# A change to a kernel

A Trainium2 kernel in raw Bass for eight cores. Each change is traced through the code before it is run; then its result is given, and at the end why.

## The inputs

From the reference program:

~~~python
kernel_name = 'mk_seq_preln_d1_jaxref_1024_893905'
def setup_inputs(seed: int = 0):
    np.random.seed(seed)
    _w = jnp.asarray
    def _L0_attn_setup():
        import jax, jax.numpy as jnp
        import numpy as np
        DIM = 1024
        EXPAND = 2
        INNER = DIM * EXPAND
        B = 4
        S = 2048
        EPS = 1e-06
        def _linear_params(key, fan_in, fan_out):
            kw, kb = jax.random.split(key)
            bound = 1.0 / np.sqrt(fan_in)
            w = jax.random.uniform(kw, (fan_out, fan_in), jnp.float32, -bound, bound)
            b = jax.random.uniform(kb, (fan_out,), jnp.float32, -bound, bound)
            return (w, b)
        key = jax.random.key(seed)
        ks = jax.random.split(key, 8)
        x = jax.random.normal(ks[0], (B, S, DIM), jnp.float32)
        in_w, in_b = _linear_params(ks[1], DIM, INNER)
        gate_w, gate_b = _linear_params(ks[2], DIM, INNER)
        b_w, b_b = _linear_params(ks[3], INNER, INNER)
        c_w, c_b = _linear_params(ks[4], INNER, INNER)
        d_w, d_b = _linear_params(ks[5], INNER, INNER)
        out_w, out_b = _linear_params(ks[6], INNER, DIM)
        a_log = jnp.zeros((INNER,), jnp.float32)
        norm_w = jnp.ones((DIM,), jnp.float32)
        return {'x': x, 'norm_w': norm_w, 'in_w': in_w, 'in_b': in_b, 'gate_w': gate_w, 'gate_b': gate_b, 'b_w': b_w, 'b_b': b_b, 'c_w': c_w, 'c_b': c_b, 'd_w': d_w, 'd_b': d_b, 'out_w': out_w, 'out_b': out_b, 'a_log': a_log}
    _L0_attn_in = _L0_attn_setup()
    def _L0_ffn_setup():
        import jax, jax.numpy as jnp
        import numpy as np
        DIM = 1024
        HIDDEN = 3072
        SCALE = 1.0 / 127.0
        def _dequant(w_int, dtype):
            return w_int.astype(dtype) * jnp.asarray(SCALE, dtype)
        key = jax.random.key(seed)
        k_x, k_g, k_u, k_d = jax.random.split(key, 4)
        x = jax.random.normal(k_x, (4, 2048, DIM), dtype=jnp.float32)
        w_gate = jax.random.randint(k_g, (HIDDEN, DIM), -127, 128, dtype=jnp.int32)
        w_up = jax.random.randint(k_u, (HIDDEN, DIM), -127, 128, dtype=jnp.int32)
        w_down = jax.random.randint(k_d, (DIM, HIDDEN), -127, 128, dtype=jnp.int32)
        return {'x': x, 'w_gate': w_gate, 'w_up': w_up, 'w_down': w_down}
    _L0_ffn_in = _L0_ffn_setup()
    _d = {
        "L0_attn_x": _L0_attn_in["x"],
        "L0_attn_norm_w": _L0_attn_in["norm_w"],
        "L0_attn_in_w": _L0_attn_in["in_w"],
        "L0_attn_in_b": _L0_attn_in["in_b"],
        "L0_attn_gate_w": _L0_attn_in["gate_w"],
        "L0_attn_gate_b": _L0_attn_in["gate_b"],
        "L0_attn_b_w": _L0_attn_in["b_w"],
        "L0_attn_b_b": _L0_attn_in["b_b"],
        "L0_attn_c_w": _L0_attn_in["c_w"],
        "L0_attn_c_b": _L0_attn_in["c_b"],
        "L0_attn_d_w": _L0_attn_in["d_w"],
        "L0_attn_d_b": _L0_attn_in["d_b"],
        "L0_attn_out_w": _L0_attn_in["out_w"],
        "L0_attn_out_b": _L0_attn_in["out_b"],
        "L0_attn_a_log": _L0_attn_in["a_log"],
        "L0_ffn_w_gate": _L0_ffn_in["w_gate"],
        "L0_ffn_w_up": _L0_ffn_in["w_up"],
        "L0_ffn_w_down": _L0_ffn_in["w_down"],
    }
    _x0 = _d["L0_attn_x"]
    _d["L0_attn_x"] = jax.random.normal(jax.random.fold_in(jax.random.key(seed), 1), (8, 4096, 1024), dtype=_x0.dtype)
    del _x0
    return _d
~~~

## The kernel

This version passes the check below. Parts that the changes do not touch are left out, as marked.

~~~python
import contextlib
import numpy as np
import concourse.bass as bass
import concourse.mybir as mybir
from concourse.bass_utils import run_bass_kernel_spmd
F32 = mybir.dt.float32
BF16 = mybir.dt.bfloat16
I32 = mybir.dt.int32
AF = mybir.ActivationFunctionType
ALU = mybir.AluOpType
P = 128
DM = 1024
INNER = 2048
HID = 3072
DK = DM // P
IK = INNER // P
HK = HID // P
L = 512
FFS = 1.0 / 127.0
EPS_LN = 1e-5
EPS_RMS = 1e-6
# ... lines 22 to 32 stand in the diff
    toks = NC * L
    nc = bass.Bass("TRN2", target_bir_lowering=False)
    d_x = nc.dram_tensor("x", [DM, toks], F32, kind="ExternalInput").ap()
    d_y = nc.dram_tensor("y", [DM, toks], F32, kind="ExternalOutput").ap()
    d_bias = nc.dram_tensor("bias", [P, 96], F32, kind="ExternalInput").ap()
    d_nw = nc.dram_tensor("nw", [P, DK], F32, kind="ExternalInput").ap()
    d_ob = nc.dram_tensor("ob", [P, DK], F32, kind="ExternalInput").ap()
    dw_d1 = nc.dram_tensor("dw_d1", [IK // 2, P, 2 * 4 * P], F32, kind="ExternalInput").ap()
    dw_d = nc.dram_tensor("dw_d", [IK - 4, P, UNIT], F32, kind="ExternalInput").ap()
    dw_ok = nc.dram_tensor("dw_ok", [IK // 2, P, 2 * DM], F32, kind="ExternalInput").ap()
    dw_o = nc.dram_tensor("dw_o", [DK, P, UNIT], F32, kind="ExternalInput").ap()
    dw_a = nc.dram_tensor("dw_a", [16, P, UNIT], F32, kind="ExternalInput").ap()
    dw_b = nc.dram_tensor("dw_b", [32, P, UNIT], F32, kind="ExternalInput").ap()
# ... lines 46 to 52 stand in the diff
    with contextlib.ExitStack() as ctx:
        e = ctx.enter_context
        def sb(name, shape, dt=F32):
            return e(nc.sbuf_tensor(name, shape, dt))
        def sem(name):
            return e(nc.semaphore(name))
        s_bias = sb("s_bias", [P, 96])
        s_a = sb("s_a", [P, IK])
        s_h = sb("s_h", [P, IK])
        s_nw = sb("s_nw", [P, DK])
# ... lines 63 to 66 left out
        s_x = sb("s_x", [P, 3, DK, L])
        s_xn = sb("s_xn", [P, 2, DK, L], BF16)
        s_u = sb("s_u", [P, 2 * IK * L], BF16)
        s_y = sb("s_y", [P, 2 * IK * L], BF16)
        s_mean = sb("s_mean", [P, L])
        s_r = sb("s_r", [P, L])
        s_rr = sb("s_rr", [P, L])
        s_t = sb("s_t", [P, L])
        s_sum = sb("s_sum", [P, L])
        s_sqs = sb("s_sqs", [P, L])
# ... lines 77 to 83 stand in the diff
        pb = [e(nc.psum_tensor(f"pb{i}", [P, 512], F32)) for i in range(8)]
        u_v = s_u[:].rearrange("p (s k t) -> p s k t", s=2, k=IK)
        y_v = s_y[:].rearrange("p (s k t) -> p s k t", s=2, k=IK)
# ... lines 87 to 92 stand in the diff
        m_x = [sem(f"m_x{f}") for f in range(DK)]
# ... lines 94 to 99 stand in the diff
        m_w = [sem(f"m_w{i}") for i in range(NS)]
        m_cf = [sem(f"m_cf{i}") for i in range(6)]
        m_cn = [sem(f"m_cn{i}") for i in range(3)]
        m_so = sem("m_so")
        p_fold = sem("p_fold")
# ... lines 105 to 110 stand in the diff
        p_st = sem("p_st")
        v_init = sem("v_init")
# ... lines 113 to 115 left out
        v_fd = sem("v_fd")
# ... lines 117 to 121 left out
        v_sr1 = sem("v_sr1")
        v_xn = sem("v_xn")
# ... lines 124 to 129 stand in the diff
        v_sub2 = sem("v_sub2")
        v_xn2 = sem("v_xn2")
# ... lines 132 to 137 left out
        a_sh = sem("a_sh")
        a_hi = sem("a_hi")
        a_r = sem("a_r")
# ... lines 141 to 167 stand in the diff
            return c if c < 2 else 4 * (c // 2) + c % 2
        def norm_2(c):
            return 4 * (c // 2) + 2 + c % 2
        def cast_val(n):
            return 16 * (n // NS + (1 if n % NS >= 4 else 0))
        def pe_program(t):
            def wait_bank(n, i):
                n -= 3
                if n < 0:
                    return
                if n < FOLD_G:
                    t.wait_ge(a_fold, 2 * n + i + 1)
                    return
# ... lines 181 to 192 stand in the diff
                        t.wait_ge(v_x2, 8 * c + 2 * (r - 24) + i + 1)
            def wait_unit(n):
                if n < CAST_U:
                    t.wait_ge(m_d[n % NS], cast_val(n))
                else:
                    first = CAST_U + (n - CAST_U) % NS
                    t.wait_ge(m_w[n % NS], 16 * ((n - first) // NS + 1))
            def stats(q):
                t.wait_ge(v_lo, 2 * q + 2)
                if q >= 1:
                    t.wait_ge(v_mo, 4 * q)
# ... lines 204 to 209 stand in the diff
                    for i in range(8):
                        mm = t.matmul(pb[i][:], d1_v[:, k, P * (i // 2):P * (i // 2) + P],
                                      o_v[:, k, 512 * (i % 2):512 * (i % 2) + 512],
                                      start=k == 0, stop=k == IK - 1)
                        if k == IK - 1:
                            mm.then_inc(p_fold, 1)
            for it in range(4, IK):
                wait_unit(it)
                for h in range(2):
                    wait_bank(it, h)
                    for k in range(IK):
                        mm = t.matmul(bank(it, h)[:], s_w[:, it % NS, k], o_v[:, k, 512 * h:512 * h + 512],
                                      start=k == 0, stop=k == IK - 1)
                    mm.then_inc(p_fold, 1)
# ... lines 224 to 229 left out
                elif it == 14:
                    t.wait_ge(v_mo, 8)
                    t.wait_ge(v_ob, 1)
                    for j in range(DK):
                        for k in range(IK):
                            mm = t.matmul(pb[7][:, 2 * j:2 * j + 2], o_v[:, k, P * j:P * j + P], s_db[:, k],
                                          start=k == 0, stop=k == IK - 1)
                    mm.then_inc(p_ob, 1)
            for p in range(NP):
                for j in range(IK):
                    n = unit_a(p, j)
                    wait_unit(n)
                    for s in range(2):
                        c, b = 2 * p + s, pair_a(p, j, s)
                        for i in range(2):
                            wait_bank(b, i)
                            for k in range(DK):
                                if j == 0 and i == 0:
                                    t.wait_ge(v_xn, 8 * c + k + 1)
# ... lines 249 to 267 stand in the diff
                        b, i = pair_o(c, j), j % 2
# ... lines 269 to 271 left out
                        for k in range(IK):
                            t.matmul(bank(b, i)[:], s_w[:, n % NS, k], u_v[:, s, k],
                                     start=k == 0, stop=False)
# ... lines 275 to 281 stand in the diff
                        mm.then_inc(p_o, 1)
                        if s == 1 and j == 1:
                            stats(norm_2(c - 1))
                for s in range(2):
                    c = 2 * p + s
                    for jh in range(HK):
                        n, b = unit_f(c, jh), pair_f(c, jh)
                        wait_unit(n)
                        for i in range(2):
                            wait_bank(b, i)
                            for k in range(DK):
                                if jh == 0 and i == 0:
                                    t.wait_ge(v_xn2, 8 * c + k + 1)
                                mm = t.matmul(bank(b, i)[:], s_w[:, n % NS, 8 * i + k], s_xn[:, s, k],
                                              start=k == 0, stop=k == DK - 1)
                            mm.then_inc(p_f, 1)
# ... lines 298 to 301 left out
                    for j in range(DK):
                        b, i = pair_n(c, j), j % 2
                        wait_bank(b, i)
                        for k in range(HK):
# ... lines 306 to 311 left out
                            mm = t.matmul(bank(b, i)[:], s_w[:, n % NS, tile % 16], h_v[:, k],
# ... lines 313 to 316 left out
        def dve_program(v):
# ... lines 318 to 326 left out
            def add_sum(q, x, f):
                if f == 0:
                    return
                if f == 1:
# ... lines 331 to 333 left out
                    v.tensor_add(s_sum[:], x[:, 0], x[:, 1]).then_inc(v_s, 1)
                else:
                    v.wait_ge(v_s, 7 * q + f - 1)
                    v.tensor_add(s_sum[:], s_sum[:], x[:, f]).then_inc(v_s, 1)
            def add_sq(q, f):
# ... lines 339 to 341 left out
                if f == 1:
                    v.tensor_add(s_sqs[:], s_sq[:, 0], s_sq[:, 1]).then_inc(v_q, 1)
                else:
                    v.wait_ge(v_q, 7 * q + f - 1)
                    v.tensor_add(s_sqs[:], s_sqs[:], s_sq[:, f % 2]).then_inc(v_q, 1)
            def low_parts(q):
                if q >= 1:
# ... lines 349 to 355 stand in the diff
            def moments(q):
                last_apply(q)
                v.wait_ge(p_st, 2 * q + 1)
                v.tensor_scalar(s_mean[:], pb[6][:], 1.0 / DM, None, ALU.mult).then_inc(v_mo, 1)
                v.wait_ge(p_st, 2 * q + 2)
                v.tensor_scalar(s_t[:], pb[7][:], 1.0 / DM, None, ALU.mult).then_inc(v_mo, 1)
                v.wait_ge(v_mo, 4 * q + 1)
                v.scalar_tensor_tensor(s_rr[:], s_mean[:], -1.0, s_mean[:], ALU.mult,
                                       ALU.mult).then_inc(v_mo, 1)
                v.wait_ge(v_mo, 4 * q + 3)
                v.scalar_tensor_tensor(s_rr[:], s_t[:], EPS_LN, s_rr[:], ALU.add,
                                       ALU.add).then_inc(v_mo, 1)
            def rms_argument(c):
                v.wait_ge(a_rm, 3 * c + 1)
                v.tensor_scalar(s_rr[:], s_rr[:], -EPS_LN, 1.0 + EPS_RMS, ALU.mult,
                                ALU.add).then_inc(v_ra, 1)
            def apply_1(c, f):
                x, sr = s_x[:, c % 3], s_sr[:, f % 2]
                if f >= 2:
                    v.wait_ge(v_w, 8 * c + f - 1)
# ... lines 376 to 381 left out
                v.tensor_sub(sr, x[:, f], s_mean[:]).then_inc(v_sub1, 1)
                v.wait_ge(v_sub1, 8 * c + f + 1)
                v.tensor_mul(sr, sr, s_r[:]).then_inc(v_sr1, 1)
                v.wait_ge(v_sr1, 8 * c + f + 1)
                v.scalar_tensor_tensor(s_xn[:, c % 2, f], sr, s_nw[:, f:f + 1], s_rr[:],
                                       ALU.mult, ALU.mult).then_inc(v_xn, 1)
                v.tensor_add(x[:, f], x[:, f], sr).then_inc(v_w, 1)
            def apply_2(c, f):
                x, sr = s_x[:, c % 3], s_sr[:, f % 2]
                if f >= 2:
                    v.wait_ge(v_xn2, 8 * c + f - 1)
                elif f == 0:
                    last_apply(norm_2(c))
                    v.wait_ge(a_r, 2 * norm_2(c) + 2)
                    v.wait_ge(p_a, 64 * (c // 2) + 64)
# ... lines 397 to 402 stand in the diff
                v.wait_ge(m, 16)
            v.wait_ge(a_db, 1)
            v.tensor_sub(s_db[:, :, 1], s_bias[:, 64:80], s_db[:, :, 0]).then_inc(v_ob, 1)
            for c in range(2):
                for f in range(DK):
                    v.wait_ge(m_xs[c][f], 16)
                    add_sum(c, s_x[:, c], f)
# ... lines 410 to 421 left out
            v.tensor_copy(s_obt[:], pb[7][:, 0:2 * DK]).then_inc(v_ob, 1)
# ... lines 423 to 427 left out
            for p in range(NP):
                for j in range(IK):
                    for s in range(2):
                        m, b = 32 * p + 2 * j + s, pair_a(p, j, s)
                        v.wait_ge(p_a, 2 * m + 1)
# ... lines 433 to 462 stand in the diff
                    v.wait_ge(v_w, 8 * c + 8)
                    for j in range(DK):
                        b = pair_o(c, j)
                        v.wait_ge(p_o, 8 * c + j + 1)
                        v.scalar_tensor_tensor(x[:, j], bank(b, j % 2)[:], s_ob[:, j:j + 1], x[:, j],
                                               ALU.add, ALU.add).then_inc(v_x1, 1)
# ... lines 469 to 471 left out
                        if j >= 1:
                            v.wait_ge(v_x1, 8 * c + j + 1)
# ... lines 474 to 535 left out
        def act_program(s_):
            def square(q, x, f):
                if f >= 2:
                    s_.wait_ge(v_q, 7 * q + max(1, f - 2))
                elif q >= 1:
                    s_.wait_ge(v_q, 7 * q)
                s_.activation(s_sq[:, f % 2], x[:, f], AF.Square).then_inc(a_sq, 1)
            def high_parts(q):
                if q >= 1:
# ... lines 545 to 553 stand in the diff
            def inv_std(q):
                s_.wait_ge(v_mo, 4 * q + 4)
                s_.activation(s_t[:], s_rr[:], AF.Ln).then_inc(a_r, 1)
                s_.wait_ge(a_r, 2 * q + 1)
                s_.activation(s_r[:], s_t[:], AF.Exp, scale=-0.5).then_inc(a_r, 1)
# ... lines 559 to 568 left out
            s_.activation(s_a[:], s_bias[:, 80:96], AF.Sigmoid, scale=-1.0).then_inc(a_a, 1)
            s_.activation(s_db[:, :, 0], s_bias[:, 64:80], AF.Identity).then_inc(a_db, 1)
# ... lines 571 to 594 left out
            for p in range(NP):
                for j in range(IK):
                    for s in range(2):
                        m, b = 32 * p + 2 * j + s, pair_a(p, j, s)
                        s_.wait_ge(p_a, 2 * m + 2)
                        if j >= 1:
                            s_.wait_ge(v_u, m - 1)
                        elif p >= 1:
# ... lines 603 to 618 stand in the diff
                    for j in range(DK):
                        if s == 1 and j == 0:
                            high_parts(q - 1)
                        s_.wait_ge(v_x1, 8 * c + j + 1)
                        square(q, s_x[:, c % 3], j)
                        if s == 1 and j == 1:
                            inv_std(q - 1)
                for s in range(2):
                    c = 2 * p + s
                    for jh in range(HK):
# ... lines 629 to 632 left out
                        else:
                            s_.wait_ge(v_scan, 32 * p + 32)
# ... lines 635 to 647 left out
                        elif p + 1 < NP:
# ... lines 649 to 654 left out
                            elif jh == 21:
# ... lines 656 to 660 left out
        def wait_free(q, n):
            n -= NS
            if n < FOLD_U:
                q.wait_ge(p_fold, max(8, 2 * n + 2))
# ... lines 665 to 679 stand in the diff
                    q.wait_ge(p_n, 8 * c + (16 * (r - 24) + 15) // HK + 1)
        def pool_program(g):
            def load(n, src):
                if n >= NS:
                    wait_free(g, n)
                g.dma_start(s_w[:, n % NS].rearrange("p k j -> p (k j)"),
                            src).then_inc(m_d[n % NS], 16)
            def cast(i):
                if i < 16:
                    g.dma_start(cw_f[i], dw_f[i]).then_inc(m_cf[i // 4], 16)
                elif i < 24:
                    g.dma_start(cw_o[2 * (i - 16) + 1], dw_o[i - 16]).then_inc(m_co[(i - 16) // 4], 16)
                elif i < 32:
# ... lines 693 to 698 stand in the diff
                            dw_ok[k0 // 2, :, DM * i:DM * (i + nk)]).then_inc(m, 16)
                g.dma_start(d1_v[:, k0:k0 + nk].rearrange("p k i -> p (k i)"),
                            dw_d1[k0 // 2, :, 4 * P * i:4 * P * (i + nk)]).then_inc(m, 16)
            for it in range(4, IK):
                load(it, dw_d[it - 4])
            for j in range(16):
                load(unit_a(0, j), dw_a[j])
# ... lines 706 to 714 stand in the diff
                g.wait_ge(p_o, i + 1)
# ... lines 716 to 719 left out
            for c in range(NC - 1):
                for j in range(DK):
                    g.wait_ge(v_x2, 8 * c + j + 1)
                    if c >= 1:
                        g.wait_ge(m_y[j], 16 * c)
# ... lines 725 to 730 stand in the diff
                        g.dma_start(s_x[:, c % 3, f],
                                    d_x[P * f:P * f + P, (c + 3) * L:(c + 4) * L]).then_inc(m_x[f], 16)
            for j in range(DK):
                g.wait_ge(m_y[j], 16 * (NC - 1))
        def sp_program(q):
            def load(n, src):
                wait_free(q, n)
                q.dma_start(s_w[:, n % NS].rearrange("p k j -> p (k j)"),
                            src).then_inc(m_w[n % NS], 16)
            def save(n, dst):
                q.wait_ge(m_d[n % NS], cast_val(n))
                q.dma_start(dst, s_w[:, n % NS].rearrange("p k j -> p (k j)")
                            ).then_inc(m_wb[n % NS], 16)
            for m, (dst, src) in zip(m_const, ((s_bias, d_bias), (s_nw, d_nw), (s_ob, d_ob))):
                q.dma_start(dst[:], src).then_inc(m, 16)
            for c in range(2):
                q.wait_ge(m_f[(5, 8)[c]], 32)
                for f in range(DK):
                    q.dma_start(s_x[:, c, f], d_x[P * f:P * f + P, c * L:c * L + L]
                                ).then_inc(m_xs[c][f], 16)
            cw_od = cw_o.rearrange("(m i) p k -> i p m k", i=2)[0]
            for j in range(16):
                if j == 9:
                    q.wait_ge(a_fold, 32)
# ... lines 755 to 768 stand in the diff
                        q.wait_ge(m_so, 16)
                    for j in range(16):
                        if c == 0 and j % 8 == 0:
                            q.wait_ge(m_co[j // 8], 64)
                        load(unit_o(c, j // 2, j % 2), cw_o[j])
# ... lines 774 to 784 left out
            for j in range(DK):
                q.wait_ge(v_x2, 8 * c + j + 1)
                q.dma_start(d_y[P * j:P * j + P, c * L:c * L + L],
                            s_x[:, c % 3, j]).then_inc(m_ye[j], 16)
# ... lines 789 to 807 left out
def _prep_host(inputs):
# ... lines 809 to 824 left out
    out = dict(
# ... lines 826 to 832 left out
        dw_b=asc(np.stack([units(w("b_w")), units(w("c_w"))], axis=1).reshape(32, P, UNIT)),
# ... lines 834 to 857 left out
~~~

## The check

Each version is built for the chip and then run in the instruction-level simulator with its race detector on. The run must end, and the outputs must be finite and agree with the reference within bounds. A version can fail by a data race, a semaphore race, a deadlock, NaN or inf, wrong values, a read of memory that it has not written, or a refusal by the build. The simulator fills memory that was never written with NaN and refuses most reads of bytes that still belong to an earlier tile.

## Change 1, to the kernel above

~~~diff
--- before.py
+++ after.py
@@ -22,11 +22,15 @@
 UNIT = 16 * P
 NS = 11
 FOLD_U = IK
-PAIR_U = 16 + 32 + 2 * (16 + 24 + 12)
+REST_U = 2 * (16 + 24 + 12)
+PAIR_U = 16 + 32 + REST_U
+PAIR_S = 16 + 56 + REST_U
+QW = 8 * P
+ROWS = tuple(i // 2 + 8 * (i % 2) for i in range(IK))
 CAST_U = FOLD_U + 16 + 32
 SLICES = ((0, 1), (1, 1)) + tuple((k, 2) for k in range(2, IK, 2))
 FOLD_G = 16
-PAIR_G = 128
+PAIR_G = 129
 def build_nc(n_chunks=8):
     NC = n_chunks
     NP = NC // 2
@@ -46,7 +50,7 @@
     dw_f = nc.dram_tensor("dw_f", [24, P, UNIT], I32, kind="ExternalInput").ap()
     dw_n = nc.dram_tensor("dw_n", [12, P, UNIT], I32, kind="ExternalInput").ap()
     cw_a = nc.dram_tensor("cw_a", [16, P, UNIT], BF16, kind="Internal").ap()
-    cw_b = nc.dram_tensor("cw_b", [32, P, UNIT], BF16, kind="Internal").ap()
+    cw_s = nc.dram_tensor("cw_s", [8, P, 14 * QW], BF16, kind="Internal").ap()
     cw_f = nc.dram_tensor("cw_f", [24, P, UNIT], BF16, kind="Internal").ap()
     cw_n = nc.dram_tensor("cw_n", [12, P, UNIT], BF16, kind="Internal").ap()
     cw_o = nc.dram_tensor("cw_o", [16, P, UNIT], BF16, kind="Internal").ap()
@@ -77,7 +81,7 @@
         s_sq = sb("s_sq", [P, 2, L])
         s_sr = sb("s_sr", [P, 2, L])
         s_hl = sb("s_hl", [P, 2, L], BF16)
-        s_sh = sb("s_sh", [P // 2, 2, L])
+        s_sh = sb("s_sh", [P, 2, L])
         s_hs = sb("s_hs", [P, 2, L])
         s_gb = sb("s_gb", [P, 2, L])
         s_w = sb("s_w", [P, NS, 16, P], BF16)
@@ -87,6 +91,21 @@
         h_v = s_u[:, 0:HK * L].rearrange("p (k t) -> p k t", k=HK)
         o_v = s_u[:].rearrange("p (k m) -> p k m", k=IK)
         d1_v = s_w[:, 0:4].rearrange("p u k j -> p (u k j)").rearrange("p (k i) -> p k i", k=IK)
+        xn_k = [s_xn[:, i // 8, i % 8] for i in range(16)]
+        sq_b = s_sq[:].rearrange("p i t -> p (i t)").bitcast(BF16).rearrange("p (i t) -> p i t", i=4)
+        sh_b = s_sh[:].rearrange("p i t -> p (i t)").bitcast(BF16).rearrange("p (i t) -> p i t", i=4)
+        def x_b(i):
+            return s_x[:, i].rearrange("p f t -> p (f t)").bitcast(BF16)
+        def usum(p, x, k):
+            if x < 4:
+                i = 8 * (x - 2) + k
+                return x_b((2 * p + 2) % 3)[:, L * i:L * i + L]
+            if x == 4:
+                return (sq_b if k < 4 else sh_b)[:, k % 4]
+            return xn_k[8 * (x - 5) + k]
+        wsum = [s_xn[:].rearrange("p s k t -> p (s k t)")[:, 0:5 * QW], x_b(2)[:, 0:5 * QW]]
+        t_bc = [[s_gb[:, 0], s_gb[:, 1]], [s_sum[:], s_sqs[:]]]
+        t_hs = [[s_hs[:, 0], s_hs[:, 1]], [s_sr[:, 0], s_sr[:, 1]]]
         od_v = s_y[:].rearrange("p (m k j) -> p m k j", m=DK, k=IK)
         m_const = [sem(f"m_const{i}") for i in range(3)]
         m_xs = [[sem(f"m_xs{c}{f}") for f in range(DK)] for c in range(2)]
@@ -94,6 +113,7 @@
         m_y = [sem(f"m_y{f}") for f in range(DK)]
         m_f = [sem(f"m_f{i}") for i in range(len(SLICES))]
         m_co = [sem(f"m_co{i}") for i in range(2)]
+        m_ws = [sem(f"m_ws{i}") for i in range(2)]
         m_ye = [sem(f"m_ye{f}") for f in range(DK)]
         m_d = [sem(f"m_d{i}") for i in range(NS)]
         m_wb = [sem(f"m_wb{i}") for i in range(NS)]
@@ -105,6 +125,7 @@
         p_ob = sem("p_ob")
         p_a = sem("p_a")
         p_b = sem("p_b")
+        p_s = sem("p_s")
         p_o = sem("p_o")
         p_f = sem("p_f")
         p_n = sem("p_n")
@@ -124,6 +145,16 @@
         v_w = sem("v_w")
         v_u = sem("v_u")
         v_scan = sem("v_scan")
+        v_ws = sem("v_ws")
+        v_us = sem("v_us")
+        v_c12 = sem("v_c12")
+        v_m1c22 = sem("v_m1c22")
+        v_m3c22 = sem("v_m3c22")
+        v_c22 = sem("v_c22")
+        v_m7c11 = sem("v_m7c11")
+        v_m1c11 = sem("v_m1c11")
+        v_c11 = sem("v_c11")
+        v_c21 = sem("v_c21")
         v_hc = sem("v_hc")
         v_y = sem("v_y")
         v_x1 = sem("v_x1")
@@ -141,27 +172,40 @@
         a_rm = sem("a_rm")
         a_sig = sem("a_sig")
         a_b = sem("a_b")
+        a_m5 = sem("a_m5")
+        a_m2 = sem("a_m2")
+        g_y = sem("g_y")
         a_silu = sem("a_silu")
+        def base(p):
+            return FOLD_U + (PAIR_U + PAIR_S * (p - 1) if p else 0)
+        def rest(p):
+            return base(p) + (PAIR_S if p else PAIR_U) - REST_U
+        def product_bank(g, x):
+            return pb[(7 * (g % 16) + x) % 8]
         def unit_a(p, j):
-            return FOLD_U + PAIR_U * p + j
-        def unit_b(p, j, i):
-            return FOLD_U + PAIR_U * p + 16 + 2 * j + i
+            return base(p) + j
+        def unit_b(pos, i):
+            return base(0) + 16 + 2 * pos + i
+        def unit_s(p, j, q):
+            return base(p) + 16 + 7 * j + q
         def unit_o(c, j, i):
-            return FOLD_U + PAIR_U * (c // 2) + 48 + 16 * (c % 2) + 2 * j + i
+            return rest(c // 2) + 16 * (c % 2) + 2 * j + i
         def unit_f(c, jh):
-            return FOLD_U + PAIR_U * (c // 2) + 80 + 36 * (c % 2) + jh
+            return rest(c // 2) + 32 + 36 * (c % 2) + jh
         def unit_n(c, i):
-            return FOLD_U + PAIR_U * (c // 2) + 80 + 36 * (c % 2) + 24 + i
+            return rest(c // 2) + 32 + 36 * (c % 2) + 24 + i
+        def group(p, j, i):
+            return 16 * (p - 1) + 2 * j + i
         def pair_a(p, j, s):
             return FOLD_G + PAIR_G * p + 2 * j + s
-        def pair_b(p, j, s):
-            return FOLD_G + PAIR_G * p + 32 + 2 * j + s
+        def pair_b(pos, s):
+            return FOLD_G + 32 + 2 * pos + s
         def pair_o(c, j):
-            return FOLD_G + PAIR_G * (c // 2) + 64 + 4 * (c % 2) + j // 2
+            return FOLD_G + PAIR_G * (c // 2) + 65 + 4 * (c % 2) + j // 2
         def pair_f(c, jh):
-            return FOLD_G + PAIR_G * (c // 2) + 72 + 28 * (c % 2) + jh
+            return FOLD_G + PAIR_G * (c // 2) + 73 + 28 * (c % 2) + jh
         def pair_n(c, j):
-            return FOLD_G + PAIR_G * (c // 2) + 96 + 28 * (c % 2) + j // 2
+            return FOLD_G + PAIR_G * (c // 2) + 97 + 28 * (c % 2) + j // 2
         def bank(n, i):
             return pb[2 * (n % 3) + i]
         def norm_1(c):
@@ -181,12 +225,23 @@
                 p, r = divmod(n - FOLD_G, PAIR_G)
                 if r < 32:
                     t.wait_ge(v_u, 32 * p + r + 1)
-                elif r < 64:
-                    t.wait_ge(v_y if i else a_b, 32 * p + r - 32 + 1)
-                elif r < 72:
-                    t.wait_ge(v_x1, 16 * p + 2 * (r - 64) + i + 1)
-                else:
-                    c, r = 2 * p + (r - 72) // 28, (r - 72) % 28
+                elif r < 65:
+                    if p == 0:
+                        r = {62: 62, 63: 63, 64: 61}.get(r, r)
+                        t.wait_ge(v_y if i else a_b, r - 32 + 1)
+                    elif r == 62:
+                        if i:
+                            t.wait_ge(a_m5, group(p, 7, 1) + 1)
+                        else:
+                            t.wait_ge(v_c21, group(p, 7, 0) + 1)
+                    elif r == 63:
+                        t.wait_ge(v_m3c22 if i else a_m2, group(p, 7, 1) + 1)
+                    else:
+                        t.wait_ge(v_m7c11 if i else v_m1c11, group(p, 7, 1) + 1)
+                elif r < 73:
+                    t.wait_ge(v_x1, 16 * p + 2 * (r - 65) + i + 1)
+                else:
+                    c, r = 2 * p + (r - 73) // 28, (r - 73) % 28
                     if r < 24:
                         t.wait_ge(v_hf if i else a_silu, 24 * c + r + 1)
                     else:
@@ -204,6 +259,28 @@
                 for i in range(2):
                     t.matmul(pb[6 + i][:], s_ones[:], s_hl[:, i], start=True,
                              stop=True).then_inc(p_st, 1)
+            def block_bc(p, j, i):
+                g = group(p, j, i)
+                free = (a_m5, a_m2, v_m3c22, v_m1c11, v_m7c11, v_c22, v_c21)
+                def product(x, rhs):
+                    h = 7 * i + x
+                    n = unit_s(p, j, h // 2)
+                    if h % 2 == 0 or x == 0:
+                        wait_unit(n)
+                    if x >= 1 and 2 * j + i >= 1:
+                        t.wait_ge(free[x - 1], g)
+                    elif x == 0 and 2 * j + i >= 2:
+                        t.wait_ge(free[6], g - 1)
+                    for k in range(8):
+                        if j == 0 and i == 0 and x >= 2:
+                            t.wait_ge(v_us, 40 * (p - 1) + (24 if x < 5 else 8 * x - 16 + k + 1))
+                        mm = t.matmul(product_bank(g, x)[:], s_w[:, n % NS, 8 * (h % 2) + k], rhs[k],
+                                      start=k == 0, stop=k == 7)
+                    mm.then_inc(p_s, 1)
+                product(0, [u_v[:, 1, 8 + k] for k in range(8)])
+                product(1, [u_v[:, 0, k] for k in range(8)])
+                for x in range(2, 7):
+                    product(x, [usum(p, x, k) for k in range(8)])
             for (k0, nk), m in zip(SLICES, m_f):
                 t.wait_ge(m, 32)
                 for k in range(k0, k0 + nk):
@@ -249,19 +326,25 @@
                                 mm = t.matmul(bank(b, i)[:], s_w[:, n % NS, 8 * i + k], s_xn[:, s, k],
                                               start=k == 0, stop=k == DK - 1)
                             mm.then_inc(p_a, 1)
-                for j in range(IK):
-                    for i in range(2):
-                        n = unit_b(p, j, i)
-                        wait_unit(n)
-                        for s in range(2):
-                            b = pair_b(p, j, s)
-                            wait_bank(b, i)
-                            if j == 0 and i == 0:
-                                t.wait_ge(v_u, 32 * p + 31 + s)
-                            for k in range(IK):
-                                mm = t.matmul(bank(b, i)[:], s_w[:, n % NS, k], u_v[:, s, k],
-                                              start=k == 0, stop=k == IK - 1)
-                            mm.then_inc(p_b, 1)
+                if p == 0:
+                    for pos in range(IK):
+                        for i in range(2):
+                            n = unit_b(pos, i)
+                            wait_unit(n)
+                            for s in range(2):
+                                b = pair_b(pos, s)
+                                wait_bank(b, i)
+                                if pos == 0 and i == 0:
+                                    t.wait_ge(v_u, 31 + s)
+                                for k in range(IK):
+                                    mm = t.matmul(bank(b, i)[:], s_w[:, n % NS, k], u_v[:, s, k],
+                                                  start=k == 0, stop=k == IK - 1)
+                                mm.then_inc(p_b, 1)
+                else:
+                    t.wait_ge(v_u, 32 * p + 32)
+                    for j in range(8):
+                        for i in range(2):
+                            block_bc(p, j, i)
                 for s in range(2):
                     c = 2 * p + s
                     for j in range(DK):
@@ -275,7 +358,10 @@
                         n = unit_o(c, j, 1)
                         wait_unit(n)
                         if j == 0:
-                            t.wait_ge(v_y, 32 * p + 31 + s)
+                            if p == 0:
+                                t.wait_ge(v_y, 31 + s)
+                            else:
+                                t.wait_ge(g_y, 32 * p)
                         for k in range(IK):
                             mm = t.matmul(bank(b, i)[:], s_w[:, n % NS, k], y_v[:, s, k],
                                           start=False, stop=k == IK - 1)
@@ -349,7 +435,7 @@
                     v.wait_ge(p_st, 2 * q)
                 for i, total in ((0, s_sum), (1, s_sqs)):
                     v.wait_ge(a_sh, 2 * q + i + 1)
-                    v.tensor_add(total[0:64], total[0:64], s_sh[:, i]).then_inc(v_fd, 1)
+                    v.tensor_add(total[0:64], total[0:64], s_sh[0:64, i]).then_inc(v_fd, 1)
                 for i, total in ((0, s_sum), (1, s_sqs)):
                     v.wait_ge(a_hi, 2 * q + i + 1)
                     v.tensor_sub(s_hl[64:128, i], total[0:64], s_hl[0:64, i]).then_inc(v_lo, 1)
@@ -397,6 +483,105 @@
                 v.tensor_sub(sr, x[:, f], s_mean[:]).then_inc(v_sub2, 1)
                 v.wait_ge(v_sub2, 8 * c + f + 1)
                 v.tensor_mul(s_xn[:, c % 2, f], sr, s_r[:]).then_inc(v_xn2, 1)
+            def scan(m, row, b, hs):
+                v.tensor_tensor_scan(hs, s_a[:, row:row + 1].broadcast_to((P, L)), b,
+                                     s_h[:, row:row + 1], ALU.mult, ALU.add).then_inc(v_scan, 1)
+                v.wait_ge(v_scan, m + 1)
+                v.tensor_copy(s_h[:, row:row + 1], hs[:, L - 1:L]).then_inc(v_hc, 1)
+            def w_sums(j, i):
+                g = 2 * j + i
+                out = wsum[g % 2]
+                w = []
+                for pos in (2 * j, 2 * j + 1):
+                    n = unit_b(pos, i)
+                    v.wait_ge(m_d[n % NS], cast_val(n))
+                    for h in range(2):
+                        w.append(s_w[:, n % NS, 8 * h:8 * h + 8].rearrange("p k j -> p (k j)"))
+                w11, w12, w21, w22 = w
+                if g >= 2:
+                    v.wait_ge(m_ws[g % 2], 32 * (g // 2))
+                v.tensor_add(out[:, 0:QW], w11, w12).then_inc(v_ws, 1)
+                v.tensor_add(out[:, QW:2 * QW], w21, w22).then_inc(v_ws, 1)
+                v.tensor_add(out[:, 2 * QW:3 * QW], w11, w22).then_inc(v_ws, 1)
+                v.tensor_sub(out[:, 3 * QW:4 * QW], w12, w22).then_inc(v_ws, 1)
+                v.tensor_sub(out[:, 4 * QW:5 * QW], w21, w11).then_inc(v_ws, 1)
+            def first_bc():
+                for pos in range(IK):
+                    row = ROWS[pos]
+                    for s in range(2):
+                        m = 2 * pos + s
+                        if m >= 2:
+                            v.wait_ge(v_y, m - 1)
+                        if s == 1:
+                            v.wait_ge(v_hc, m)
+                        v.wait_ge(a_b, m + 1)
+                        scan(m, row, s_gb[:, s], s_hs[:, s])
+                    w_sums(pos // 2, pos % 2)
+                    for s in range(2):
+                        m, b = 2 * pos + s, pair_b(pos, s)
+                        v.wait_ge(p_b, 4 * pos + 3 + s)
+                        v.scalar_tensor_tensor(y_v[:, s, row], bank(b, 1)[:], s_bias[:, 48 + row:49 + row],
+                                               s_hs[:, s], ALU.add, ALU.mult).then_inc(v_y, 1)
+            def u_sum(p, x, k):
+                u11, u12, u21, u22 = u_v[:, 0, k], u_v[:, 1, k], u_v[:, 0, 8 + k], u_v[:, 1, 8 + k]
+                out = usum(p, x, k)
+                if x == 2:
+                    v.tensor_sub(out, u12, u22).then_inc(v_us, 1)
+                elif x == 3:
+                    v.tensor_add(out, u11, u22).then_inc(v_us, 1)
+                elif x == 4:
+                    v.tensor_add(out, u21, u22).then_inc(v_us, 1)
+                elif x == 5:
+                    v.tensor_add(out, u11, u12).then_inc(v_us, 1)
+                else:
+                    v.tensor_sub(out, u21, u11).then_inc(v_us, 1)
+            def block(p, j, i):
+                g = group(p, j, i)
+                m5, m2, m3, m1, m7, m6, m4 = (product_bank(g, x) for x in range(7))
+                lo = s_bias[:, 32 + 16 * i + j:33 + 16 * i + j]
+                hi = s_bias[:, 40 + 16 * i + j:41 + 16 * i + j]
+                (c11, c12), (c21, c22) = t_bc
+                v.wait_ge(p_s, 7 * g + 3)
+                v.wait_ge(a_m5, g + 1)
+                v.scalar_tensor_tensor(c12, m3[:], lo, s_mean[:], ALU.add, ALU.add).then_inc(v_c12, 1)
+                if j == 0 and i == 0:
+                    for k in range(8):
+                        u_sum(p, 6, k)
+                v.wait_ge(p_s, 7 * g + 4)
+                v.wait_ge(a_m2, g + 1)
+                v.scalar_tensor_tensor(c22, m1[:], hi, s_r[:], ALU.add, ALU.subtract).then_inc(v_m1c22, 1)
+                v.wait_ge(v_m1c22, g + 1)
+                v.tensor_add(c22, m3[:], c22).then_inc(v_m3c22, 1)
+                v.wait_ge(p_s, 7 * g + 5)
+                v.scalar_tensor_tensor(c11, m7[:], lo, s_mean[:], ALU.add, ALU.subtract).then_inc(v_m7c11, 1)
+                v.wait_ge(v_m7c11, g + 1)
+                v.tensor_add(c11, m1[:], c11).then_inc(v_m1c11, 1)
+                v.wait_ge(p_s, 7 * g + 6)
+                v.wait_ge(v_m3c22, g + 1)
+                v.tensor_add(c22, m6[:], c22).then_inc(v_c22, 1)
+                v.wait_ge(p_s, 7 * g + 7)
+                v.wait_ge(v_m1c11, g + 1)
+                v.tensor_add(c11, m4[:], c11).then_inc(v_c11, 1)
+                v.scalar_tensor_tensor(c21, m4[:], hi, s_r[:], ALU.add, ALU.add).then_inc(v_c21, 1)
+            def bc(p):
+                v.wait_ge(p_a, 64 * p + 64)
+                v.wait_ge(v_w, 16 * p + 16)
+                for k in range(8):
+                    u_sum(p, 5, k)
+                for j in range(8):
+                    y0 = 32 * p + 4 * j
+                    if p >= 2 or j >= 1:
+                        v.wait_ge(g_y, y0 - 32)
+                    block(p, j, 0)
+                    g = group(p, j, 0)
+                    for m, (done, r, s) in enumerate(((v_c11, 0, 0), (v_c12, 0, 1),
+                                                      (v_c21, 1, 0), (v_c22, 1, 1))):
+                        if s == 1:
+                            v.wait_ge(v_hc, y0 + m)
+                        v.wait_ge(done, g + 1)
+                        scan(y0 + m, j + 8 * r, t_bc[r][s], t_hs[r][s])
+                    v.wait_ge(v_hc, y0 + 4)
+                    block(p, j, 1)
             v.memset(s_ones[:], 1.0).then_inc(v_init, 1)
             v.memset(s_h[:], 0.0).then_inc(v_init, 1)
             for m in m_const:
@@ -433,30 +618,21 @@
                         v.wait_ge(a_sig, m + 1)
                         v.scalar_tensor_tensor(u_v[:, s, j], bank(b, 0)[:], s_bias[:, j:j + 1],
                                                s_gb[:, s], ALU.add, ALU.mult).then_inc(v_u, 1)
+                    if p >= 1 and j >= 8:
+                        if j == 8:
+                            for m in m_y:
+                                v.wait_ge(m, 32 * p)
+                        v.wait_ge(v_u, 32 * p + 2 * j + 2)
+                        for x in (2, 3, 4):
+                            u_sum(p, x, j - 8)
                 if p == 0:
                     v.wait_ge(a_a, 1)
                     v.wait_ge(v_init, 2)
                     v.wait_ge(m_so, 16)
-                for j in range(IK):
-                    for s in range(2):
-                        m = 32 * p + 2 * j + s
-                        if m >= 2:
-                            v.wait_ge(v_y, m - 1)
-                        if j == 0 and s == 0 and p >= 1:
-                            v.wait_ge(v_hc, m)
-                        elif s == 1:
-                            v.wait_ge(v_hc, m)
-                        v.wait_ge(a_b, m + 1)
-                        v.tensor_tensor_scan(s_hs[:, s], s_a[:, j:j + 1].broadcast_to((P, L)),
-                                             s_gb[:, s], s_h[:, j:j + 1],
-                                             ALU.mult, ALU.add).then_inc(v_scan, 1)
-                        v.wait_ge(v_scan, m + 1)
-                        v.tensor_copy(s_h[:, j:j + 1], s_hs[:, s, L - 1:L]).then_inc(v_hc, 1)
-                    for s in range(2):
-                        m, b = 32 * p + 2 * j + s, pair_b(p, j, s)
-                        v.wait_ge(p_b, 64 * p + 4 * j + 3 + s)
-                        v.scalar_tensor_tensor(y_v[:, s, j], bank(b, 1)[:], s_bias[:, 48 + j:49 + j],
-                                               s_hs[:, s], ALU.add, ALU.mult).then_inc(v_y, 1)
+                    v.wait_ge(p_a, 64)
+                    first_bc()
+                else:
+                    bc(p)
                 for s in range(2):
                     c = 2 * p + s
                     x, q = s_x[:, c % 3], norm_2(c)
@@ -545,9 +721,9 @@
                     s_.wait_ge(p_st, 2 * q)
                     s_.wait_ge(v_fd, 2 * q)
                 s_.wait_ge(v_s, 7 * q + 7)
-                s_.activation(s_sh[:, 0], s_sum[64:128], AF.Identity).then_inc(a_sh, 1)
+                s_.activation(s_sh[0:64, 0], s_sum[64:128], AF.Identity).then_inc(a_sh, 1)
                 s_.wait_ge(v_q, 7 * q + 7)
-                s_.activation(s_sh[:, 1], s_sqs[64:128], AF.Identity).then_inc(a_sh, 1)
+                s_.activation(s_sh[0:64, 1], s_sqs[64:128], AF.Identity).then_inc(a_sh, 1)
                 for i, total in ((0, s_sum), (1, s_sqs)):
                     s_.wait_ge(v_fd, 2 * q + i + 1)
                     s_.activation(s_hl[0:64, i], total[0:64], AF.Identity).then_inc(a_hi, 1)
@@ -603,16 +779,30 @@
                             s_.wait_ge(v_hf, 48 * p)
                         s_.activation(s_gb[:, s], bank(b, 1)[:], AF.Sigmoid,
                                       bias=s_bias[:, 16 + j:17 + j]).then_inc(a_sig, 1)
-                for j in range(IK):
-                    for s in range(2):
-                        m, b = 32 * p + 2 * j + s, pair_b(p, j, s)
-                        s_.wait_ge(p_b, 64 * p + 4 * j + 1 + s)
-                        if j >= 1:
-                            s_.wait_ge(v_scan, m - 1)
-                        else:
-                            s_.wait_ge(v_u, 32 * p + 31 + s)
-                        s_.activation(s_gb[:, s], bank(b, 0)[:], AF.Identity,
-                                      bias=s_bias[:, 32 + j:33 + j]).then_inc(a_b, 1)
+                if p == 0:
+                    for pos in range(IK):
+                        row = ROWS[pos]
+                        for s in range(2):
+                            m, b = 2 * pos + s, pair_b(pos, s)
+                            s_.wait_ge(p_b, 4 * pos + 1 + s)
+                            if pos >= 1:
+                                s_.wait_ge(v_scan, m - 1)
+                            else:
+                                s_.wait_ge(v_u, 31 + s)
+                            s_.activation(s_gb[:, s], bank(b, 0)[:], AF.Identity,
+                                          bias=s_bias[:, 32 + row:33 + row]).then_inc(a_b, 1)
+                else:
+                    for j in range(8):
+                        for i in range(2):
+                            g = group(p, j, i)
+                            s_.wait_ge(p_s, 7 * g + 1)
+                            if g >= 1:
+                                s_.wait_ge(v_m7c11, g)
+                            s_.activation(s_mean[:], product_bank(g, 0)[:], AF.Identity).then_inc(a_m5, 1)
+                            s_.wait_ge(p_s, 7 * g + 2)
+                            if g >= 1:
+                                s_.wait_ge(v_c21, g)
+                            s_.activation(s_r[:], product_bank(g, 1)[:], AF.Identity).then_inc(a_m2, 1)
                 for s in range(2):
                     c = 2 * p + s
                     q = norm_2(c)
@@ -665,15 +855,21 @@
                 return
             if n < CAST_U:
                 q.wait_ge(m_wb[n % NS], 16 * ((n - FOLD_U - (n - FOLD_U) % NS) // NS + 1))
-            p, r = divmod(n - FOLD_U, PAIR_U)
+            p = 0 if n < base(1) else 1 + (n - base(1)) // PAIR_S
+            r = n - base(p)
             if r < 16:
                 q.wait_ge(p_a, 64 * p + 4 * r + 4)
-            elif r < 48:
-                q.wait_ge(p_b, 64 * p + 2 * (r - 16) + 2)
-            elif r < 80:
-                q.wait_ge(p_o, 16 * p + (r - 48) // 2 + 1)
+            elif n < rest(p):
+                if p == 0:
+                    q.wait_ge(p_b, 2 * (r - 16) + 2)
+                    q.wait_ge(v_ws, 10 * ((r - 16) // 4) + 5 * (r % 2) + 5)
+                else:
+                    q.wait_ge(p_s, 112 * (p - 1) + 2 * (r - 16) + 2)
+            elif n < rest(p) + 32:
+                q.wait_ge(p_o, 16 * p + (n - rest(p)) // 2 + 1)
             else:
-                c, r = 2 * p + (r - 80) // 36, (r - 80) % 36
+                r = n - rest(p) - 32
+                c, r = 2 * p + r // 36, r % 36
                 if r < 24:
                     q.wait_ge(p_f, 48 * c + 2 * r + 2)
                 else:
@@ -693,6 +889,13 @@
                     g.dma_start(cw_f[i - 8], dw_f[i - 8]).then_inc(m_cf[(i - 8) // 4], 16)
                 else:
                     g.dma_start(cw_n[i - 32], dw_n[i - 32]).then_inc(m_cn[(i - 32) // 4], 16)
+            def multiply(p):
+                for j in range(8):
+                    y0 = 32 * (p - 1) + 4 * j
+                    done = group(p, j, 1) + 1
+                    for m, r, s in ((v_c12, 0, 1), (v_c22, 1, 1), (v_c11, 0, 0), (v_c21, 1, 0)):
+                        g.wait_ge(m, done)
+                        g.tensor_mul(y_v[:, s, j + 8 * r], t_bc[r][s], t_hs[r][s]).then_inc(g_y, 1)
             for (k0, nk), m in zip(SLICES, m_f):
                 i = k0 % 2
                 g.dma_start(o_v[:, k0:k0 + nk].rearrange("p k m -> p (k m)"),
@@ -706,9 +909,10 @@
                 if j % 2 == 1:
                     cast(j // 2)
             for j in range(32):
-                load(unit_b(0, j // 2, j % 2), dw_b[j])
+                load(unit_b(j // 2, j % 2), dw_b[2 * ROWS[j // 2] + j % 2])
                 if j % 2 == 1:
                     cast(8 + j // 2)
+            g.wait_ge(m_ws[1], 32 * 8)
             for f in range(DK):
                 g.dma_start(s_x[:, 2, f], d_x[P * f:P * f + P, 2 * L:3 * L]).then_inc(m_x[f], 16)
             for i in range(12):
@@ -725,6 +929,9 @@
                     g.dma_start(d_y[P * j:P * j + P, c * L:c * L + L],
                                 s_x[:, c % 3, j]).then_inc(m_y[j], 16)
                 if c + 3 < NC:
+                    if c % 2 == 1:
+                        multiply((c + 1) // 2)
+                        g.wait_ge(p_s, 112 * ((c + 1) // 2))
                     for f in range(DK):
                         g.wait_ge(m_y[f], 16 * (c + 1))
                         g.wait_ge(m_x[f], 16 * (c + 1))
@@ -755,14 +962,35 @@
                     q.dma_start(cw_od, od_v.rearrange("p m k j -> p m (k j)")
                                 ).then_inc(m_so, 16)
                 save(unit_a(0, j), cw_a[j])
-            for j in range(32):
-                save(unit_b(0, j // 2, j % 2), cw_b[j])
+            def save_sums(j, i):
+                g = 2 * j + i
+                q.wait_ge(v_ws, 5 * g + 5)
+                h = 7 * i * QW
+                q.dma_start(cw_s[j, :, h:h + 2 * QW], wsum[g % 2][:, 0:2 * QW]).then_inc(m_ws[g % 2], 16)
+                q.dma_start(cw_s[j, :, h + 3 * QW:h + 6 * QW],
+                            wsum[g % 2][:, 2 * QW:5 * QW]).then_inc(m_ws[g % 2], 16)
+            for j in range(9):
+                if j < 8:
+                    for pos in (2 * j, 2 * j + 1):
+                        for i in range(2):
+                            n, h = unit_b(pos, i), (7 * i + (2, 6)[pos % 2]) * QW
+                            q.wait_ge(m_d[n % NS], cast_val(n))
+                            q.dma_start(cw_s[j, :, h:h + QW],
+                                        s_w[:, n % NS, 8 * (pos % 2):8 * (pos % 2) + 8].rearrange(
+                                            "p k j -> p (k j)")).then_inc(m_wb[n % NS], 16)
+                if j >= 1:
+                    for i in range(2):
+                        save_sums(j - 1, i)
             for p in range(NP):
                 if p >= 1:
                     for j in range(16):
                         load(unit_a(p, j), cw_a[j])
-                    for j in range(32):
-                        load(unit_b(p, j // 2, j % 2), cw_b[j])
+                    if p == 1:
+                        for m in m_ws:
+                            q.wait_ge(m, 32 * 8)
+                    for j in range(8):
+                        for i in range(7):
+                            load(unit_s(p, j, i), cw_s[j, :, UNIT * i:UNIT * i + UNIT])
                 for s in range(2):
                     c = 2 * p + s
                     if c == 0:
~~~

### Trace

1. Hunks in order.
- Constants: `PAIR_S`, `QW`, `ROWS`; `PAIR_G` 128→129.
- DRAM: `cw_b` becomes `cw_s`.
- `s_sh` grows to 128 partitions.
- Aliases: `usum` over `s_x`, `s_sq`, `s_sh`, `s_xn`; `wsum` over `s_xn` and `x_b(2)`; `t_bc`, `t_hs` over `s_gb`, `s_sum`, `s_sqs`, `s_hs`, `s_sr`.
- New semaphores: `m_ws`, `p_s`, `v_ws`, `v_us`, the `v_c…`/`v_m…` family, `a_m5`, `a_m2`, `g_y`.
- Index functions for units, banks and groups.
- PE: `wait_bank` cases, `block_bc`, the split on `p == 0`, the `g_y` wait.
- DVE: `s_sh[0:64]`, `w_sums`, `first_bc`, `u_sum`, `block`, `bc`.
- ACT: `s_sh[0:64]`, the m5/m2 copies.
- `wait_free` cases.
- Pool: `multiply`, the reordered `dw_b`, waits on `m_ws[1]` and `p_s`.
- SP: `save_sums`, the w11/w22 saves, `unit_s` loads.

2. Is the seven-product algebra right? Weights in `cw_s` order: w11+w12, w21+w22, w11, w11+w22, w12-w22, w21-w11, w22. The plain ones come from `(2, 6)[pos % 2]`: w11 from the first half of row j, w22 from the second half of row j+8. Right sides: u22, u11, u12-u22, u11+u22, u21+u22, u11+u12, u21-u11. These are Strassen's M5, M2, M3, M1, M7, M6, M4. `block` forms c12=m3+m5, c22=m1-m2+m3+m6, c11=m7-m5+m1+m4, c21=m4+m2. The biases `lo` and `hi` sit at 32+16i+j and 40+16i+j. The algebra is right.

3. PSUM banks: `(7 * (g % 16) + x) % 8`. Group 0 uses 0..6; group 1 uses 7,0,1,2,3,4,5; group 15 uses 1..7. For x≥1 the former owner is x-1 of group g-1, and `t.wait_ge(free[x - 1], g)` names its last reader (m3 `v_m3c22`, m1 `v_m1c11`). For x=0 it is m4 of group g-2, covered by `t.wait_ge(free[6], g - 1)`. Afterwards `pair_o` starts at bank 0 (16+65=81, 81%3=0): pb0 is m4 of group 14, pb1 is m5, pb2 m2, pb3 m3, pb4 m1, pb5 m7; the r=62, 63, 64 cases match. For p=0, r=64 maps to 61, also bank pair 2. Stats in pb6/pb7 follow `t.wait_ge(g_y, 32 * p)`, which follows `v_c22` and `v_c21`. Ordered.

4. Slot reuse in pair 0's B units: `10 * ((r - 16) // 4) + 5 * (r % 2) + 5`. At r=16 this gives 5 (group 0), at r=17, 10 (group 1), at r=47, 80 (group 15). It agrees with `w_sums`. Could loading stall? Group 2's sums need `m_ws[0]` at 32, for which SP needs unit r=23, whose slot held r=12, an A unit. At group 4, `m_ws[0]` at 64 needs r=27, whose slot held r=16, released by `v_ws` 5. The pipeline moves.

5. `usum` over the third x slot: for p=1, x_b(1) is chunk 1's slot, guarded by `v.wait_ge(m, 32 * p)`: 32 means the stores of chunks 0 and 1. It is refilled after `g.wait_ge(p_s, 112 * ((c + 1) // 2))`. For x=5, 6 in `s_xn`, `v.wait_ge(p_a, 64 * p + 64)` covers PE's reads. `s_mean` and `s_r` are rewritten by ACT only after `v_m7c11` and `v_c21` of the preceding group. These are ordered too.

6. `wsum` has DMA readers. `wsum[0]` is elements 0..5119 of `s_xn`: all of `s_xn[:, 0]` (8·512=4096) and two rows of `s_xn[:, 1]`. Writers are even groups 0, 2, …, 14, first guarded by `v.wait_ge(p_a, 64)`. SP reads them with two DMAs per group, 32 on `m_ws[0]`. Group 2 waits 32, group 14 waits `32 * (g // 2)`=224, which covers groups 0..12. Group 14's DMAs take the semaphore to 256. Who waits for 256 on `m_ws[0]`?

7. Uses of `m_ws`: DVE in `w_sums` up to 224; Pool `g.wait_ge(m_ws[1], 32 * 8)`, which is the other buffer; SP `for m in m_ws: q.wait_ge(m, 32 * 8)` under `p == 1`, after pair 0's loads and the `unit_a(1, j)` loads have been issued. The next writer of those bytes is DVE: `apply_2(0, 0)` does `v.tensor_mul(s_xn[:, c % 2, f], sr, s_r[:])`. Its f=0 waits are `last_apply`, `a_r` and `p_a` at 64. `last_apply` is left out, but it is unchanged and cannot name the new `m_ws`.

8. Does an indirect edge close it? `apply_2(0, …)` follows `p_o` for chunk 0, which follows `m_w` of the `unit_o` loads. SP issues those after `save_sums(7, 0)`, but without waiting for its completion. The Trainium skill (DMA: Bandwidth & Descriptors) states that completion is not FIFO per issuing engine and that a queue is no substitute for the semaphore. `wait_free` there waits `m_wb`, on other DMAs. Pool's wait on `m_ws[1]` covers odd groups. So no edge orders group 14's DMA reads of `wsum[0]` before DVE overwrites `s_xn[:, 0]`: a write against an outstanding read, in pair 0.

9. `wsum[1]`: its last group 15 is awaited by Pool before the refill of `s_x[:, 2, f]`. That one is closed.

10. Pool's `multiply`: called under `if c + 3 < NC` and `c % 2 == 1`. The input has 8×4096 tokens for eight cores, so with L=512 the default NC=8 holds, NP=4. c=1 gives `multiply(1)`, c=3 gives `multiply(2)`, c=5 fails 8<8. `multiply(3)` never runs, so `g_y` stops at 64. In `bc(3)` j=0 waits 96-32=64 and passes; j=1 waits 68 for ever, and PE waits 96. This is a certain hang in the last pair, provided the run reaches it.

11. Operands: `tensor_mul` on Pool uses SBUF only; the DVE block ops take one PSUM input each. `s_sh` grows by no bytes per partition, since the first [64] shape already reserves them. No refusal is visible.

12. Weighing: two faults stand. The hang of step 10 occurs on every schedule but only in pair 3. The missing wait on `m_ws[0]` at 256 is absent on every schedule, and its conflicting access comes in pair 0, at `apply_2(0, 0)`. The detector judges ordering by semaphores, so the race should be reported first; if it counts only accesses that overlap in time, the hang in pair 3 would be seen instead. The forecast is a data race on `s_xn` between SP's `save_sums(7, 0)` DMAs and DVE.

Verdict before the run: it fails with a data race (chance of passing: 2 in 100).

### Result

The version deadlocked.

~~~text
DeadlockException: Deadlock detected!
simulate(): machine quiescent with 5 timeline(s) still parked — deadlock:
  Core 0: DVE is stuck at I-19430 (EventSemaphore, just before kernel.py:546): g_y (Sem252) is 64 and must be >= 68. Everything found on this core that adds to it has run; PL I-22855 (TensorTensor, kernel.py:898) is the last in program order.
  Core 0: ACT is stuck at I-22006 (EventSemaphore, just before kernel.py:801): v_m7c11 (Sem229) is 34 and must be >= 35. DVE I-19440 (TensorScalarPtr, kernel.py:556) would add 1, but comes 10 instructions after I-19430, where DVE is stuck; 13 more instructions would add to it.
  Core 0: PL is stuck at I-22953 (EventSemaphore, just before kernel.py:929): v_x2 (Sem239) is 48 and must be >= 49. DVE I-20129 (TensorScalarPtr, kernel.py:698) would add 1, but comes 699 instructions after I-19430, where DVE is stuck; 15 more instructions would add to it.
  Core 0: PE is stuck at I-12584 (EventSemaphore, just before kernel.py:277): v_m3c22 (Sem227) is 34 and must be >= 35. DVE I-19438 (TensorTensor, kernel.py:554) would add 1, but comes 8 instructions after I-19430, where DVE is stuck; 13 more instructions would add to it.
  Core 0: SP is stuck at I-24180 (EventSemaphore, just before kernel.py:945): p_s (Sem203) is 248 and must be >= 250. PE I-12592 (Matmult, kernel.py:277) would add 1, but comes 8 instructions after I-12584, where PE is stuck; 87 more instructions would add to it.
~~~

## Trying a fix

Step 10 found this fault: Pool's last multiply is from `multiply(2)`, so g_y stays at 64 while DVE needs 68 at `bc(3)`, j=1; ACT, PE, SP and Pool wait behind it. `multiply(3)` must run at c=5, outside `if c + 3 < NC`, before Pool waits for v_x2 at 49.

~~~diff
--- before.py
+++ after.py
@@ -929,7 +929,8 @@
                     g.dma_start(d_y[P * j:P * j + P, c * L:c * L + L],
                                 s_x[:, c % 3, j]).then_inc(m_y[j], 16)
+                if c % 2 == 1:
+                    multiply((c + 1) // 2)
                 if c + 3 < NC:
                     if c % 2 == 1:
-                        multiply((c + 1) // 2)
                         g.wait_ge(p_s, 112 * ((c + 1) // 2))
                     for f in range(DK):
~~~

The loop reaches c=1, 3 and 5, so pairs 1 to 3 each add 32 to g_y and PE's 96 is met. Chunk 5's stores are issued before `multiply(3)`, so DVE's wait for m_y at 96 closes no cycle. Calls 1 and 2 keep their order. The remaining risk is what the hang hid: a race in the last pair, or the rounding of the bf16 sums exceeding the bounds. A pass is likelier. Chance of passing: 80 in 100.

The patched version passed the check.

The pass confirms that the third call was the missing one and that nothing it hid fails the check. The wait on `m_ws[0]` was not added, so the race forecast in the trace is not what the check sees; the patched version was not run on a chip. The patch cures the fault and adds no wait beyond those inside `multiply(3)`: the refill's `p_s` wait stays under its condition, and chunk 6's stores depend on pair 3's products anyway. No part of the change is given up.

## Why change 1 failed

The deciding rule comes from the code: `multiply` holds the only printed increments of `g_y`, 32 per call (8 values of `j`, 4 products each), so the waits of pairs 1 to 3 need three calls. A refill is needed only while a chunk `c + 3` exists; the products are needed in every pair from 1 on. Before the change DVE formed y itself and raised `v_y` in the same loop over `p`, so no refill condition could drop a pair's count. On a chip (not run) the same count is never reached, so it would hang there too.

The trace in hindsight. Step 10 had the right numbers; step 12 ranked them below a doubtful race. Step 8 is where it went wrong: "no edge orders group 14's DMA reads". It took "completion is not FIFO per issuing engine" as covering every pair. Within one queue of one DMA engine, a later packet's write comes after an earlier packet's read.

Both the save DMAs and the later `unit_o` loads are issued by SP over 128 partitions, so likely on all 16 engines each. A full `m_w` count then covers the older reads, and PE's `p_o`, for which DVE waits, carries it to DVE. The patched version has the same `m_ws` code, and no race was reported.

Step 10's "PE waits 96" is not where PE parked: it stopped earlier, on `v_m3c22` at 34, wanting 35.

To carry over. When a helper that raises a semaphore is placed inside a prefetch condition such as `c + 3 < NC`, count its calls against the last trip of every waiter. Before calling an earlier DMA's access unordered, check whether a later same-queue DMA runs on every engine that the earlier one used, and whether its full count is waited for.
